# A change to a kernel

A Trainium2 kernel in raw Bass. Each change is traced through the code before it is run; then its result is given, and at the end why.

## The inputs

From the reference program:

~~~python
kernel_name = 'mk_gnn_ffn_d2_gnn_r8_30ad30'
~~~

The reference program's inputs, by name, type and shape:

~~~text
x: float32 [6250, 256]
src: int32 [100000]
dst: int32 [100000]
L0_gnn_W: float32 [256, 256]
L0_gnn_a_l: float32 [1, 4, 64]
L0_gnn_a_r: float32 [1, 4, 64]
L0_ffn_Wr: float32 [256, 8]
L0_ffn_br: float32 [8]
L0_ffn_W1: float32 [8, 256, 512]
L0_ffn_b1: float32 [8, 512]
L0_ffn_W2: float32 [8, 512, 256]
L0_ffn_b2: float32 [8, 256]
L0_ffn_gamma: float32 [256]
L0_ffn_beta: float32 [256]
L1_gnn_W1: float32 [512, 256]
L1_gnn_g1: float32 [512]
L1_gnn_b1: float32 [512]
L1_gnn_W2: float32 [256, 512]
L1_gnn_g2: float32 [256]
L1_gnn_b2: float32 [256]
L1_ffn_gate_w: float32 [256, 8]
L1_ffn_gate_b: float32 [8]
L1_ffn_w1: float32 [8, 256, 1024]
L1_ffn_b1: float32 [8, 1024]
L1_ffn_w2: float32 [8, 1024, 256]
L1_ffn_b2: float32 [8, 256]
~~~

## The kernel

This version passes the check below. Parts that the changes do not touch are left out, as marked.

~~~python
from contextlib import ExitStack
import concourse.bass as bass
from concourse import mybir
ALU = mybir.AluOpType
ACT = mybir.ActivationFunctionType
AX = mybir.AxisListType
F32 = mybir.dt.float32
F16 = mybir.dt.float16
BF16 = mybir.dt.bfloat16
I32 = mybir.dt.int32
P = 128
N = 6250
D = 256
TILES = 49
NP = TILES * P
PADS = NP - N
UNROLL = 7
GROUPS = TILES // UNROLL
# ... lines 19 to 30 left out
ZROW = NP - 1
# ... lines 32 to 34 left out
F1, X1 = 1024, 8
# ... lines 36 to 38 left out
SLOTS = 1024
EPS = 1e-5
# ... lines 41 to 43 left out
def groups(eng, body):
    with eng.Fori(0, GROUPS // 2) as i:
        body(2 * i, 0, i)
        body(2 * i + 1, 1, i)
# ... lines 48 to 54 stand in the diff
    c.pidx = sb("pidx", [P, 1], F32)
    c.ident = sb("ident", [P, P], F32)
    c.ones = sb("ones", [P, P], F32)
    c.below = sb("below", [P, P], F32)
    c.upto = sb("upto", [P, P], F32)
    c.zeros = sb("zeros", [P, EC], F32)
    c.zeros16 = sb("zeros16", [P, HALF], F16)
    c.neghalf = sb("neghalf", [P, UNROLL], F32)
# ... lines 63 to 69 stand in the diff
            nc.gpsimd.iota(c.iota[:, :], [[1, ET]], base=0, channel_multiplier=0,
                           allow_small_or_imprecise_dtypes=True).then_inc(made, 1)
            nc.gpsimd.iota(c.iota16[:, :], [[1, ET]], base=0, channel_multiplier=0,
                           allow_small_or_imprecise_dtypes=True).then_inc(made, 1)
            nc.gpsimd.iota(c.pidx[:, :], [[1, 1]], base=0, channel_multiplier=1,
                           allow_small_or_imprecise_dtypes=True).then_inc(made, 1)
            nc.gpsimd.memset(c.neghalf[:, :], -0.5).then_inc(made, 1)
            nc.gpsimd.memset(c.ones[:, :], 1.0).then_inc(made, 1)
            nc.gpsimd.memset(c.zeros[:, :], 0.0).then_inc(made, 1)
            nc.gpsimd.memset(c.zeros16[:, :], 0.0).then_inc(made, 1)
        @block.vector
        def _(dve):
            dve.wait_ge(made, 7)
            dve.tensor_scalar(c.ident[:, :], c.iota[:, 0:P], c.pidx[:, 0:1], None, ALU.is_equal)
            dve.tensor_scalar(c.valid[:, :], c.pidx[:, :], float(P - PADS), None, ALU.is_lt)
            dve.tensor_scalar(c.below[:, :], c.iota[:, 0:P], c.pidx[:, 0:1], None, ALU.is_gt)
            dve.tensor_scalar(c.upto[:, :], c.iota[:, 0:P], c.pidx[:, 0:1], None, ALU.is_ge)
# ... lines 87 to 100 stand in the diff
def recycle(nc, c):
    nc.clear_and_free_semaphores(c.sems)
    nc.all_engine_barrier()
    c.sems = []
def skewed(eng, stages, total, u):
# ... lines 106 to 109 left out
    with eng.Fori(1, total // u) as i:
        for k in range(u):
            for lag, body in stages:
                body(i * u + (k - lag), (k - lag) % u, i - 1 if k < lag else i)
    for t in range(total, total + max(lag for lag, _ in stages)):
# ... lines 115 to 127 stand in the diff
        {t: sem(f"{s}_{t}") for t in ("dst", "src")}
        for s in ("split counted summed based ended table masked scanned picked gathered_pos usedhit "
                  "pos_whole").split())
# ... lines 131 to 133 left out
    with ExitStack() as ctx:
        sb = lambda name, shape, dt: ctx.enter_context(nc.sbuf_tensor(f"sort_{name}", shape, dt))
        ps = lambda name, shape: ctx.enter_context(nc.psum_tensor(f"sort_{name}", shape, F32))
        keys = {t: sb(f"key_{t}", [EP, EC], I32) for t in ("src", "dst")}
        others = {t: sb(f"oth_{t}", [EP, EC], I32) for t in ("src", "dst")}
# ... lines 139 to 161 left out
        block = ctx.enter_context(nc.Block())
        halves = lambda t: t.rearrange("p (a b) -> p a b", a=2)
        @block.sync
        def _(sp):
# ... lines 166 to 174 stand in the diff
        def _(pool):
            pool.memset(back[:, :, :], 0).then_inc(cleared, 1)
            pool.wait_ge(emptied_table, 16)
            pool.wait_ge(positioned, 3)
            def batch(i, s):
                pool.sem_inc(passed, 1)
                pool.tensor_copy(few[:, s, :, :].rearrange("p b w -> p w b"),
                                 trio[:, :, bass.ds((4 * i + s) * B, B)]).then_inc(copied, 1)
                pool.wait_ge(copied, 4 * i + s + 1)
# ... lines 184 to 190 left out
            with pool.Fori(1, EC // (4 * B)) as i:
# ... lines 192 to 306 left out
        def _(act):
            def pay(t, k, turn):
                act.wait_ge(place_ready, t + 1)
                act.wait_ge(spread, t + 1)
                nc.scalar.activation(l12[:, k, 0, :], lo1[:, k, :], ACT.Copy, scale=pay1[:, bass.ds(t, 1)])
                nc.scalar.activation(l12[:, k, 1, :], lo1[:, k, :], ACT.Copy, scale=pay2[:, bass.ds(t, 1)]
                                     ).then_inc(paid, 1)
            skewed(act, [(0, pay)], EC, U)
# ... lines 315 to 368 left out
def normalise(dve, sem, rooted, g, x, out, st, mean, rstd, var, done=0):
# ... lines 370 to 376 left out
        last = dve.bn_stats(st[:, k, :], x[:, k, :])
# ... lines 378 to 386 left out
    dve.wait_ge(rooted, g + 1)
    for k in range(UNROLL):
        last = dve.tensor_scalar(out[:, k, :], x[:, k, :], mean[:, k:k + 1], rstd[:, k:k + 1], ALU.subtract,
                                 ALU.mult)
# ... lines 391 to 393 left out
def root(pool, c, sem, rooted, passed, g, rstd, var, done=0):
    pool.wait_ge(sem, done + g * LN_STEPS + LN_STEPS - 1)
    pool.sem_inc(passed, 1)
    pool.tensor_tensor(rstd[:, :], var[:, :], c.neghalf[:, :], ALU.pow).then_inc(rooted, 1)
# ... lines 398 to 400 left out
def project_heads(nc, c, W, a_l, a_r):
    c.phase = "heads"
    sem = lambda name: nc_sem(nc, c, name)
    wloaded, rooted, lnstep, normed, turned, xt_made, projected, evac, passed = (
        sem(s) for s in "wloaded rooted lnstep normed turned xt_made projected evac passed".split())
    xin, stored = [sem("xin0"), sem("xin1")], [sem("stored0"), sem("stored1")]
    with ExitStack() as ctx:
        sb = lambda name, shape, dt: ctx.enter_context(nc.sbuf_tensor(f"heads_{name}", shape, dt))
        ps = lambda name, shape: ctx.enter_context(nc.psum_tensor(f"heads_ps_{name}", shape, F32))
# ... lines 410 to 417 left out
        block = ctx.enter_context(nc.Block())
        @block.sync
        def _(sp):
            sp.dma_start(w[:, :, 0:D], W.rearrange("(k p) d -> p k d", p=P)).then_inc(wloaded, 16)
            for j, a in enumerate((a_l, a_r)):
                sp.dma_start(al[:, j, :], a.rearrange("a h d -> a (h d)").broadcast_to([P, D])).then_inc(wloaded, 16)
            def load(g, s, j):
                sp.wait_ge(normed, g + 1)
                sp.dma_start(x[:, s, :, :], rows(c.x0, g, D)).then_inc(xin[s], 16)
            groups(sp, load)
        @block.gpsimd
        def _(pool):
            groups(pool, lambda g, s, j: root(pool, c, lnstep, rooted, passed, g, ln[2], ln[3], done=8))
        @block.vector
        def _(dve):
# ... lines 433 to 445 left out
            base = n[0]
# ... lines 447 to 519 left out
def neighbour_max(nc, c):
    c.phase = "nmax"
    sem = lambda name: nc_sem(nc, c, name)
    copied, passed, no_made, diag_act, diag_dve, summed, reduced, cleared, scanned, picked = (
        sem(s) for s in "copied passed no_made diag_act diag_dve summed reduced cleared scanned picked".split())
    gathered = [sem(f"gathered{k}") for k in range(QUADS)]
    with ExitStack() as ctx:
        sb = lambda name, shape, dt: ctx.enter_context(nc.sbuf_tensor(f"nmax_{name}", shape, dt))
# ... lines 528 to 537 left out
        block = ctx.enter_context(nc.Block())
        @block.gpsimd
        def _(pool):
            gather_rows(pool, c.idx_s, few, c.t_hr, hr, gathered, summed, copied, passed)
# ... lines 542 to 558 left out
        def _(act):
            def diagonal(q, k, turn_):
                act.wait_ge(gathered[k], DONE * turn_ + DONE)
                act.wait_ge(summed, q * QUAD + RING - QUAD)
                for m in range(QUAD):
                    for h in range(3):
                        last = nc.scalar.activation(diag[:, k % 2, m, h, :], c.ident[:, :], ACT.Copy,
                                                    scale=hr[:, QUAD * k + m, h:h + 1])
                last.then_inc(diag_act, 1)
            skewed(act, [(0, diagonal)], ET // QUAD, QUADS)
# ... lines 569 to 605 left out
def attend(nc, c):
    c.phase = "attend"
    W = D + 4
    sem = lambda name: nc_sem(nc, c, name)
    (copied, passed, oh_made, oh_turned, oht_made, looked, scored, exped, weighed_act, weighed_dve, scattered, added,
     step, cleared) = (sem(s) for s in ("copied passed oh_made oh_turned oht_made looked scored exped weighed_act "
                                        "weighed_dve scattered added step cleared").split())
    gathered = [sem(f"gathered{k}") for k in range(QUADS)]
    with ExitStack() as ctx:
        sb = lambda name, shape, dt: ctx.enter_context(nc.sbuf_tensor(f"attend_{name}", shape, dt))
        ps = lambda name, shape: ctx.enter_context(nc.psum_tensor(f"attend_ps_{name}", shape, F32))
        few = sb("few", [P, QUADS, QUAD], I32)
        rows_h = sb("rows", [P, RING, W], F32)
# ... lines 619 to 623 left out
        block = ctx.enter_context(nc.Block())
        seen = lambda k: ps_look[:, k % 2, 0:QUAD * 8].rearrange("p (m e) -> p m e", e=8)
        @block.gpsimd
        def _(pool):
            gather_rows(pool, c.idx_s, few, c.t_h, rows_h, gathered, scattered, copied, passed)
# ... lines 629 to 681 left out
        def _(dve):
            dve.memset(c.acc[:, 0:TILES * W], 0.0).then_inc(cleared, 1)
# ... lines 684 to 720 left out
def close_attention(nc, c):
    c.phase = "close"
    W = D + 4
    sem = lambda name: nc_sem(nc, c, name)
    rooted, lnstep, summed, normed, used, passed, counted, allsummed = (
        sem(s) for s in "rooted lnstep summed normed used passed counted allsummed".split())
    xin, stored = [sem("xin0"), sem("xin1")], [sem("stored0"), sem("stored1")]
    with ExitStack() as ctx:
        sb = lambda name, shape, dt: ctx.enter_context(nc.sbuf_tensor(f"close_{name}", shape, dt))
# ... lines 730 to 733 left out
        block = ctx.enter_context(nc.Block())
        @block.sync
        def _(sp):
            def load(g, s, j):
                sp.wait_ge(summed, g + 1)
                sp.dma_start(x[:, s, :, :], rows(c.x0, g, D)).then_inc(xin[s], 16)
            groups(sp, load)
        @block.gpsimd
        def _(pool):
            groups(pool, lambda g, s, j: root(pool, c, lnstep, rooted, passed, g, ln[2], ln[3]))
        @block.vector
        def _(dve):
            dve.sem_inc(summed, 2)
            def body(g, s, j):
                acc = c.acc[:, bass.ds(g * (UNROLL * W), UNROLL * W)].rearrange("p (k w) -> p k w", w=W)
                att = acc[:, :, 0:D].rearrange("p k (h d) -> p k h d", h=HEADS)
                dve.tensor_scalar(den[:, :, :], acc[:, :, D:W], 1e-30, None, ALU.max).then_inc(counted, 1)
# ... lines 751 to 758 left out
                dve.tensor_tensor(x1[:, s], acc[:, :, 0:D], x[:, s], ALU.add).then_inc(summed, 1)
                dve.wait_ge(summed, g + 3)
                dve.wait_ge(used, g + 1)
# ... lines 762 to 766 left out
            dve.wait_ge(counted, 3 * GROUPS + 1)
        @block.scalar
        def _(act):
            act.sem_inc(stored[0], 32)
            act.sem_inc(stored[1], 32)
            def store(g, s, j):
                act.wait_ge(normed, g + 1)
                act.dma_start(rows(c.x1, g, D), x1[:, s]).then_inc(stored[s], 16)
                act.dma_start(rows(c.xn1, g, D), xn[:, s]).then_inc(stored[s], 16)
            groups(act, store)
            act.wait_ge(stored[0], 32 * 5)
            act.wait_ge(stored[1], 32 * 4)
        @block.tensor
        def _(pe):
            pe.sem_inc(used, 2)
            for b in range(2):
                pe.matmul(pcol[:, b, 0:1], c.zeros[:, 0:P], c.ones[:, 0:1], start=True, stop=False)
            def body(g, s, j):
# ... lines 785 to 789 left out
                last.then_inc(used, 1)
# ... lines 791 to 794 left out
def choose_experts(nc, c, Wr, br):
    c.phase = "choose"
    sem = lambda name: nc_sem(nc, c, name)
    loaded, step, given, expd = (sem(s) for s in "loaded step given expd".split())
    with ExitStack() as ctx:
        sb = lambda name, shape, dt: ctx.enter_context(nc.sbuf_tensor(f"choose_{name}", shape, dt))
        wr, brow = sb("wr", [P, 2, X0], F32), sb("brow", [P, X0], F32)
        mean = sb("mean", [P, 2, P], F32)
# ... lines 803 to 805 left out
        block = ctx.enter_context(nc.Block())
        @block.sync
        def _(sp):
            sp.dma_start(wr[:, :, :], Wr.rearrange("(k p) e -> p k e", p=P)).then_inc(loaded, 16)
            sp.dma_start(brow[:, :], br.rearrange("(a e) -> a e", a=1).broadcast_to([P, X0])).then_inc(loaded, 16)
        @block.tensor
        def _(pe):
            pe.wait_ge(loaded, 32)
            pe.wait_ge(step, 2)
            for b in range(2):
                last = pe.matmul(plog[:, 0:X0], mean[:, b, :], wr[:, b, :], start=(b == 0), stop=(b == 1))
            last.then_inc(given, 1)
        @block.scalar
        def _(act):
            act.wait_ge(expd, 1)
            nc.scalar.activation(e[:, :], v[:, :], ACT.Exp).then_inc(given, 1)
            act.wait_ge(expd, 2)
            nc.scalar.activation(e[:, :], v[:, :], ACT.Exp).then_inc(given, 1)
            act.wait_ge(expd, 3)
            nc.scalar.activation(two[:, 2:3], two[:, 0:1], ACT.Exp).then_inc(given, 1)
# ... lines 826 to 828 left out
            def do(ins):
                ins.then_inc(step, 1)
                n[0] += 1
                dve.wait_ge(step, n[0])
# ... lines 833 to 864 left out
def experts0(nc, c, W1, b1, W2, b2, gamma, beta):
# ... lines 866 to 868 left out
    sem = lambda name: nc_sem(nc, c, name)
    (wloaded, wready, rooted, lnstep, turned, xt_made, hidden, gelued, mixed, emptied, passed, step, out) = (
        sem(s) for s in ("wloaded wready rooted lnstep turned xt_made hidden gelued mixed emptied passed step "
                         "out").split())
    xin, stored = [sem("xin0"), sem("xin1")], [sem("stored0"), sem("stored1")]
    with ExitStack() as ctx:
        sb = lambda name, shape, dt: ctx.enter_context(nc.sbuf_tensor(f"experts0_{name}", shape, dt))
        ps = lambda name, shape: ctx.enter_context(nc.psum_tensor(f"experts0_ps_{name}", shape, F32))
# ... lines 877 to 880 left out
        gam, bet = sb("gam", [P, D], F32), sb("bet", [P, D], F32)
# ... lines 882 to 885 left out
        yo = sb("yo", [P, 2, UNROLL, D], F32)
        ln = ln_buffers(sb)
        pst, psh, psy = ps("t", [P, 2, 512]), ps("h", [P, 2, 512]), ps("y", [P, 2, 512])
        block = ctx.enter_context(nc.Block())
        @block.sync
        def _(sp):
            for m in range(2):
# ... lines 893 to 896 left out
                    sp.dma_start(b1s[:, m, :], b1[bass.ds(e, 1)].rearrange("a (k p) -> p (a k)", p=P)
                                 ).then_inc(wloaded, 16)
# ... lines 899 to 909 stand in the diff
        @block.tensor
        def _(pe):
            pe.sem_inc(hidden, 2)
            pe.wait_ge(wready, 1)
            def body(g, s, j):
                pe.wait_ge(xin[s], 32 * j + 32)
                for k in range(UNROLL):
                    q = (s + k) % 2
                    pe.wait_ge(xt_made, g * UNROLL + k + 1)
                    for b in range(2):
                        last = pe.transpose(pst[:, q, b * P:(b + 1) * P], xn[:, s, k, b * P:(b + 1) * P], c.ident[:, :])
# ... lines 921 to 937 left out
            groups(pe, body)
        @block.scalar
# ... lines 940 to 947 stand in the diff
                for k in range(UNROLL):
                    act.wait_ge(turned, g * UNROLL + k + 1)
# ... lines 950 to 952 left out
                for m in range(4 * FC):
                    f, half = m // 2, m % 2
# ... lines 955 to 965 stand in the diff
            def do(ins):
                ins.then_inc(step, 1)
                n[0] += 1
# ... lines 969 to 975 stand in the diff
                do(dve.tensor_scalar(b2s[:, m, :], b2s[:, m, :], c.share[:, m:m + 1], None, ALU.mult))
            do(dve.tensor_tensor(b2s[:, 0, :], b2s[:, 0, :], b2s[:, 1, :], ALU.add))
            dve.sem_inc(wready, 1)
            base = n[0]
            bias = b2s[:, 0:1, :].broadcast_to([P, UNROLL, D])
            wide = lambda t: t[:, :].unsqueeze(1).broadcast_to([P, UNROLL, D])
            def body(g, s, j):
                dve.wait_ge(xin[s], 32 * j + 32)
                at = base + g * (UNROLL + 4)
# ... lines 985 to 992 left out
                normalise(dve, lnstep, rooted, g, y, yo[:, s], *ln, done=g * LN_STEPS)
                dve.tensor_tensor(yo[:, s], yo[:, s], wide(gam), ALU.mult).then_inc(step, 1)
                dve.wait_ge(step, at + UNROLL + 2)
                dve.tensor_tensor(yo[:, s], yo[:, s], wide(bet), ALU.add).then_inc(step, 1)
                dve.wait_ge(step, at + UNROLL + 3)
                dve.tensor_tensor(yo[:, s], yo[:, s], xr[:, s], ALU.add).then_inc(step, 1)
# ... lines 999 to 1001 left out
def prepare_conv(nc, c):
    c.phase = "prep"
    sem = lambda name: nc_sem(nc, c, name)
    rooted, lnstep, normed, passed, step, powd = (sem(s) for s in "rooted lnstep normed passed step powd".split())
    xin, stored = [sem("xin0"), sem("xin1")], [sem("stored0"), sem("stored1")]
    with ExitStack() as ctx:
        sb = lambda name, shape, dt: ctx.enter_context(nc.sbuf_tensor(f"prep_{name}", shape, dt))
# ... lines 1009 to 1011 left out
        block = ctx.enter_context(nc.Block())
        @block.sync
        def _(sp):
            def load(g, s, j):
                sp.wait_ge(normed, g + 1)
                sp.dma_start(x[:, s], rows(c.x2, g, D)).then_inc(xin[s], 16)
            groups(sp, load)
        @block.gpsimd
        def _(pool):
            pool.wait_ge(step, 2)
            pool.tensor_tensor(c.dis[:, :], c.deg[:, :], half[:, :], ALU.pow).then_inc(powd, 1)
            groups(pool, lambda g, s, j: root(pool, c, lnstep, rooted, passed, g, ln[2], ln[3]))
        @block.scalar
        def _(act):
            act.sem_inc(stored[0], 32)
            act.sem_inc(stored[1], 32)
            def store(g, s, j):
                act.wait_ge(normed, g + 3)
                act.dma_start(rows(c.xn2, g, D), xn[:, s]).then_inc(stored[s], 16)
                act.dma_start(rows(c.t_x, g, D), xs[:, s]).then_inc(stored[s], 16)
            groups(act, store)
            act.wait_ge(stored[0], 32 * 5)
            act.wait_ge(stored[1], 32 * 4)
        @block.vector
        def _(dve):
            dve.sem_inc(normed, 2)
            dve.tensor_scalar(half[:, :], c.zeros[:, 0:TILES], -0.5, None, ALU.add).then_inc(step, 1)
# ... lines 1039 to 1043 left out
            def body(g, s, j):
# ... lines 1045 to 1047 left out
                dis = c.dis[:, bass.ds(g * UNROLL, UNROLL)].unsqueeze(2).broadcast_to([P, UNROLL, D])
                dve.tensor_tensor(xs[:, s], xn[:, s], dis, ALU.mult).then_inc(step, 1)
# ... lines 1050 to 1056 left out
def aggregate(nc, c, tag, table):
    c.phase = tag
    sem = lambda name: nc_sem(nc, c, name)
    copied, passed, oh_made, scattered, added = (sem(s) for s in "copied passed oh_made scattered added".split())
# ... lines 1061 to 1066 left out
        block = ctx.enter_context(nc.Block())
        @block.gpsimd
        def _(pool):
            gather_rows(pool, c.idx_d, few, table, sent, gathered, scattered, copied, passed)
# ... lines 1071 to 1098 left out
def conv_hidden(nc, c, W1t, g1, b1, W2t):
# ... lines 1100 to 1103 left out
    sem = lambda name: nc_sem(nc, c, name)
    (wloaded, scaled, turned, xt_made, hidden, statted, kept, passed, step, rooted, relued, sent, emptied, out) = (
        sem(s) for s in ("wloaded scaled turned xt_made hidden statted kept passed step rooted relued sent emptied "
                         "out").split())
    stored = [sem("stored0"), sem("stored1")]
    with ExitStack() as ctx:
        sb = lambda name, shape, dt: ctx.enter_context(nc.sbuf_tensor(f"conv_{name}", shape, dt))
        ps = lambda name, shape: ctx.enter_context(nc.psum_tensor(f"conv_ps_{name}", shape, F32))
# ... lines 1112 to 1121 left out
        with nc.Block() as block:
            @block.sync
            def _(sp):
                sp.dma_start(w1[:, :, :], W1t.rearrange("(k p) f -> p k f", p=P)).then_inc(wloaded, 16)
                sp.dma_start(w2[:, :, :], W2t.rearrange("(k p) f -> p k f", p=P)).then_inc(wloaded, 16)
                with nc.allow_non_contiguous_dma("norm weights, one element to a partition"):
                    sp.dma_start(gb[:, 0, :], g1.rearrange("(k p) -> p k", p=P)).then_inc(wloaded, 16)
                    sp.dma_start(gb[:, 1, :], b1.rearrange("(k p) -> p k", p=P)).then_inc(wloaded, 16)
                sp.wait_ge(wloaded, 64)
            @block.vector
            def _(dve):
                dve.sem_inc(turned, 14)
                def body(g, s, j):
                    acc = c.acc[:, bass.ds(g * (UNROLL * D), UNROLL * D)].rearrange("p (k d) -> p k d", d=D)
                    dis = c.dis[:, bass.ds(g * UNROLL, UNROLL)].unsqueeze(2).broadcast_to([P, UNROLL, D])
                    dve.wait_ge(turned, g * UNROLL + 14)
                    dve.tensor_tensor(ag[:, :, :], acc, dis, ALU.mult).then_inc(scaled, 1)
# ... lines 1139 to 1162 left out
            def _(pe):
                pe.sem_inc(hidden, 4)
                pe.wait_ge(wloaded, 64)
                def body(g, s, j):
                    pe.wait_ge(scaled, g + 1)
# ... lines 1168 to 1183 left out
        block = ctx.enter_context(nc.Block())
        @block.gpsimd
        def _(pool):
            pool.wait_ge(step, 2)
            pool.tensor_tensor(coef[:, 1, :], coef[:, 0, :], c.neghalf[:, 0:FC], ALU.pow).then_inc(rooted, 1)
        @block.vector
        def _(dve):
            n = [0]
            def do(ins):
                ins.then_inc(step, 1)
                n[0] += 1
                dve.wait_ge(step, n[0])
# ... lines 1196 to 1200 left out
            dve.wait_ge(rooted, 1)
# ... lines 1202 to 1204 left out
            base = n[0]
            def body(g, s, j):
# ... lines 1207 to 1218 left out
                dve.wait_ge(step, base + g * (UNROLL + 1) + UNROLL + 1)
# ... lines 1220 to 1222 left out
        def _(sp):
            sp.sem_inc(stored[0], 16)
            def store(g, s, j):
                sp.wait_ge(out, g + 1)
                sp.dma_start(rows(c.t_x, g, D), ag[:, :, :]).then_inc(stored[0], 16)
            groups(sp, store)
            sp.wait_ge(stored[0], 16 * 8)
        @block.scalar
        def _(act):
            act.wait_ge(step, 5)
            def body(g, s, j):
                act.wait_ge(sent, g * UNROLL + 1)
                for f in range(FC):
                    last = nc.scalar.activation(hid[:, f, :], y1[:, f, bass.ds(g * (UNROLL * P), UNROLL * P)], ACT.Relu,
                                                bias=coef[:, 4, f:f + 1], scale=coef[:, 2, f:f + 1])
                last.then_inc(relued, 1)
            groups(act, body)
# ... lines 1240 to 1251 left out
def close_conv(nc, c, g2, b2, gate_w, gate_b):
    c.phase = "closeconv"
    sem = lambda name: nc_sem(nc, c, name)
    (loaded, scaled, meaned, squared, used, varied, step, rooted, lnstep, passed, normed, turned, xt_made, given,
     taken, done2) = (sem(s) for s in ("loaded scaled meaned squared used varied step rooted lnstep passed normed "
                                       "turned xt_made given taken done2").split())
    xin, stored = [sem("xin0"), sem("xin1")], [sem("stored0"), sem("stored1")]
# ... lines 1259 to 1265 stand in the diff
        ps_m, ps_v = ps("m", [P, 512]), ps("v", [P, 512])
        with nc.Block() as block:
            @block.sync
            def _(sp):
                for t, d in ((gam, g2), (bet, b2), (gb, gate_b)):
                    sp.dma_start(t[:, :], d.rearrange("(a e) -> a e", a=1).broadcast_to([P, d.shape[0]])
                                 ).then_inc(loaded, 16)
                sp.dma_start(gw[:, :, :], gate_w.rearrange("(k p) e -> p k e", p=P)).then_inc(loaded, 16)
                sp.wait_ge(loaded, 64)
# ... lines 1275 to 1287 stand in the diff
                def add_squares(g, s, j):
                    pe.wait_ge(squared, g + 1)
                    for k in range(UNROLL):
                        real = vones if isinstance(g, int) and k == UNROLL - 1 else c.ones
                        last = pe.matmul(ps_v[:, 0:D], real[:, :], sq[:, s, k, :], start=False, stop=False)
# ... lines 1293 to 1302 stand in the diff
                def do(ins):
                    ins.then_inc(step, 1)
# ... lines 1305 to 1336 stand in the diff
        xt = sb("xt", [P, 2, 2, P], F32)
        pst, psg = ps("t", [P, 2, 512]), ps("g", [P, 2, 512])
        block = ctx.enter_context(nc.Block())
        base = 4
        @block.sync
        def _(sp):
            def load(g, s, j):
                sp.wait_ge(normed, g + 1)
                sp.dma_start(xr[:, s], rows(c.x2, g, D)).then_inc(xin[s], 16)
                sp.dma_start(x[:, s], rows(c.xn2, g, D)).then_inc(xin[s], 16)
            groups(sp, load)
        @block.gpsimd
        def _(pool):
            groups(pool, lambda g, s, j: root(pool, c, lnstep, rooted, passed, g + 1, ln[2], ln[3], done=-LN_STEPS))
        @block.vector
        def _(dve):
            dve.sem_inc(normed, 2)
            view = lambda g: c.acc[:, bass.ds(g * (UNROLL * D), UNROLL * D)].rearrange("p (k d) -> p k d", d=D)
            wide = lambda t: t[:, :].unsqueeze(1).broadcast_to([P, UNROLL, D])
            def body(g, s, j):
                at = base + 4 * g
                def do(ins, n):
                    ins.then_inc(step, 1)
                    dve.wait_ge(step, at + n)
# ... lines 1361 to 1363 left out
                do(dve.tensor_tensor(x3[:, s], view(g), wide(gam), ALU.mult), 1)
                do(dve.tensor_tensor(x3[:, s], x3[:, s], wide(bet), ALU.add), 2)
# ... lines 1366 to 1369 left out
                normalise(dve, lnstep, rooted, g + 1, x3[:, s], xn[:, s], *ln, done=g * LN_STEPS)
                dve.sem_inc(normed, 1)
                dve.wait_ge(given, g + 1)
                dve.tensor_tensor(c.logit[:, bass.ds(g * (UNROLL * X1), UNROLL * X1)].rearrange("p (k e) -> p k e", e=X1),
                                  psg[:, s, 0:UNROLL * X1].rearrange("p (k e) -> p k e", e=X1),
                                  gb[:, :].unsqueeze(1).broadcast_to([P, UNROLL, X1]), ALU.add).then_inc(taken, 1)
            groups(dve, body)
            dve.wait_ge(taken, GROUPS)
        @block.scalar
        def _(act):
# ... lines 1380 to 1382 left out
            def body(g, s, j):
                act.wait_ge(normed, g + 3)
                act.dma_start(rows(c.x3, g, D), x3[:, s]).then_inc(stored[s], 16)
                act.dma_start(rows(c.xn3, g, D), xn[:, s]).then_inc(stored[s], 16)
# ... lines 1387 to 1410 left out
def route(nc, c):
    c.phase = "route"
    sem = lambda name: nc_sem(nc, c, name)
    step, given, peed = (sem(s) for s in "step given peed".split())
    T8 = TILES * X1
    with ExitStack() as ctx:
        sb = lambda name, shape, dt: ctx.enter_context(nc.sbuf_tensor(f"route_{name}", shape, dt))
        p, e, oh, inc, tot, before, tmp = (sb(n, [P, T8], F32) for n in "p e oh inc tot before tmp".split())
        mx, sm, pm, idx, pos, kept, to, node = (sb(n, [P, TILES], F32) for n in "mx sm pm idx pos kept to node".split())
        ps1, ps2 = (ctx.enter_context(nc.psum_tensor(f"route_ps{m}", [P, 512], F32)) for m in range(2))
        block = ctx.enter_context(nc.Block())
# ... lines 1422 to 1425 left out
        def _(pool):
            nc.gpsimd.iota(node[:, :], [[P, TILES]], base=0, channel_multiplier=1,
                           allow_small_or_imprecise_dtypes=True).then_inc(peed, 1)
        @block.scalar
        def _(act):
            act.wait_ge(given, 1)
            nc.scalar.activation(e[:, :], p[:, :], ACT.Exp).then_inc(peed, 1)
        @block.tensor
        def _(pe):
            pe.wait_ge(given, 2)
            pe.matmul(ps1[:, 0:T8], c.below[:, :], oh[:, :], start=True, stop=True)
            pe.matmul(ps2[:, 0:T8], c.ones[:, :], oh[:, :], start=True, stop=True).then_inc(peed, 1)
# ... lines 1438 to 1440 left out
            def do(ins):
                ins.then_inc(step, 1)
                n[0] += 1
                dve.wait_ge(step, n[0])
# ... lines 1445 to 1482 left out
def dispatch(nc, c):
    c.phase = "dispatch"
    sem = lambda name: nc_sem(nc, c, name)
    copied, passed, free = (sem(s) for s in "copied passed free".split())
    xin, sent = [sem("xin0"), sem("xin1")], [sem("sent0"), sem("sent1")]
    with ExitStack() as ctx:
        sb = lambda name, shape, dt: ctx.enter_context(nc.sbuf_tensor(f"dispatch_{name}", shape, dt))
        x = sb("x", [P, 2, UNROLL, D], F32)
        few = sb("few", [P, 2, UNROLL], I32)
        block = ctx.enter_context(nc.Block())
        @block.sync
        def _(sp):
            def load(g, s, j):
                sp.wait_ge(free, g + 1)
                sp.dma_start(x[:, s], rows(c.xn3, g, D)).then_inc(xin[s], 16)
            groups(sp, load)
        @block.gpsimd
        def _(pool):
            pool.sem_inc(free, 2)
            def send(g, s, j):
                pool.wait_ge(xin[s], 16 * j + 16)
                pool.sem_inc(passed, 1)
                pool.tensor_copy(few[:, s, :], c.put[:, bass.ds(g * UNROLL, UNROLL)]).then_inc(copied, 1)
                pool.wait_ge(copied, g + 1)
# ... lines 1507 to 1514 left out
def experts1(nc, c, w1, b1, w2, b2):
# ... lines 1516 to 1519 left out
    sem = lambda name: nc_sem(nc, c, name)
    (turned, xt_made, hidden, relued, mixed, emptied, wfree, yfree, passed) = (
        sem(s) for s in "turned xt_made hidden relued mixed emptied wfree yfree passed".split())
    loaded, stored = [sem("loaded0"), sem("loaded1")], [sem("stored0"), sem("stored1")]
    with ExitStack() as ctx:
        sb = lambda name, shape, dt: ctx.enter_context(nc.sbuf_tensor(f"experts1_{name}", shape, dt))
        ps = lambda name, shape: ctx.enter_context(nc.psum_tensor(f"experts1_ps_{name}", shape, F32))
# ... lines 1527 to 1533 left out
        block = ctx.enter_context(nc.Block())
# ... lines 1535 to 1539 left out
        def _(sp):
            def load(e, s, j):
                sp.wait_ge(wfree, e + 1)
                one = bass.ds(e, 1)
                sp.dma_start(x[:, s], c.slots_in[bass.ds(e * SLOTS, SLOTS), :].rearrange("(k p) d -> p k d", p=P)
                             ).then_inc(loaded[s], 16)
                sp.dma_start(w1s[:, s], w1[one].rearrange("a (k p) f -> p (a k) f", p=P)).then_inc(loaded[s], 16)
                sp.dma_start(w2s[:, s], w2[one].rearrange("a (k p) f -> p (a k) f", p=P)).then_inc(loaded[s], 16)
                with nc.allow_non_contiguous_dma("a bias, one element to a partition"):
                    sp.dma_start(b1s[:, s, :], b1[one].rearrange("a (k p) -> p (a k)", p=P)).then_inc(loaded[s], 16)
                sp.dma_start(b2s[:, s, :], b2[one].broadcast_to([P, D])).then_inc(loaded[s], 16)
            experts(sp, load)
# ... lines 1552 to 1614 left out
        def _(pool):
            pool.sem_inc(yfree, 2)
            def store(e, s, j):
                pool.wait_ge(wfree, e + 3)
                pool.sem_inc(passed, 1)
                pool.dma_start(c.slots_out[bass.ds(e * CAP, (TC - 1) * P), :].rearrange("(k p) d -> p k d", p=P),
                               y[:, s, 0:TC - 1, :]).then_inc(stored[s], 16)
                pool.dma_start(c.slots_out[bass.ds(e * CAP + (TC - 1) * P, LASTM), :], y[0:LASTM, s, TC - 1, :]
                               ).then_inc(stored[s], 16)
                pool.wait_ge(stored[s], 32 * j + 32)
                pool.sem_inc(yfree, 1)
            experts(pool, store)
def combine(nc, c, out):
    c.phase = "combine"
    BIG = 3.4028234663852886e38
    sem = lambda name: nc_sem(nc, c, name)
    copied, passed, summed, step = (sem(s) for s in "copied passed summed step".split())
    xin, got, stored = ([sem(f"{n}0"), sem(f"{n}1")] for n in ("xin", "got", "stored"))
    with ExitStack() as ctx:
        sb = lambda name, shape, dt: ctx.enter_context(nc.sbuf_tensor(f"combine_{name}", shape, dt))
# ... lines 1635 to 1638 left out
        block = ctx.enter_context(nc.Block())
        tiles = lambda t, s: t[:, s, :].rearrange("p (k d) -> p k d", d=D)
        @block.sync
        def _(sp):
            def load(g, s, j):
                sp.wait_ge(summed, g + 1)
                sp.dma_start(tiles(x, s), rows(c.x3, g, D)).then_inc(xin[s], 16)
            groups(sp, load)
        @block.gpsimd
        def _(pool):
            def fetch(g, s, j):
                pool.wait_ge(summed, g + 1)
                pool.sem_inc(passed, 1)
                pool.tensor_copy(few[:, s, :], c.take[:, bass.ds(g * UNROLL, UNROLL)]).then_inc(copied, 1)
                pool.wait_ge(copied, g + 1)
# ... lines 1654 to 1667 left out
                def do(ins, n):
                    ins.then_inc(step, 1)
                    dve.wait_ge(step, 8 * g + 3 + n)
# ... lines 1671 to 1686 left out
        def _(act):
            act.sem_inc(stored[0], 16)
            act.sem_inc(stored[1], 16)
            def store(g, s, j):
                act.wait_ge(summed, g + 3)
                if isinstance(g, int):
                    at = g * UNROLL * P
                    full = (N - at) // P
                    act.dma_start(out[at:at + full * P, :].rearrange("(k p) d -> p k d", p=P), tiles(o, s)[:, 0:full]
                                  ).then_inc(stored[s], 16)
                    act.dma_start(out[at + full * P:N, :], tiles(o, s)[0:(N - at) % P, full, :]
                                  ).then_inc(stored[s], 16)
                else:
                    act.dma_start(rows(out, g, D), tiles(o, s)).then_inc(stored[s], 16)
            groups(act, store)
            act.wait_ge(stored[0], 16 * 6)
            act.wait_ge(stored[1], 16 * 4)
def build(nc, a, out):
    c = Ctx()
    with ExitStack() as ctx:
        c.ctx = ctx
        c.phase, c.sems = "setup", []
        dram = lambda name, shape, dt=F32: nc.dram_tensor(name, shape, dt, kind="Internal").ap()
        sb = lambda name, shape, dt: ctx.enter_context(nc.sbuf_tensor(name, shape, dt))
        c.x0, c.x1, c.xn1, c.x2, c.xn2, c.x3, c.xn3, c.t_x = (
            dram(name, [NP, D]) for name in ("x0", "x1", "xn1", "x2", "xn2", "x3", "xn3", "t_x"))
        c.t_h, c.t_hr = dram("t_h", [NP, D + 4]), dram("t_hr", [NP, 4])
# ... lines 1714 to 1720 stand in the diff
        c.logit = sb("logit", [P, TILES * X1], F32)
        c.put, c.take, c.gate = sb("put", [P, TILES], I32), sb("take", [P, TILES], I32), sb("gate", [P, TILES], F32)
        with ExitStack() as att:
# ... lines 1724 to 1730 stand in the diff
            neighbour_max(nc, c)
            attend(nc, c)
# ... lines 1733 to 1737 left out
        with ExitStack() as conv:
            c.acc = conv.enter_context(nc.sbuf_tensor("acc_conv", [P, TILES * D], F32))
# ... lines 1740 to 1749 left out
_INS = ['x', 'src', 'dst', 'L0_gnn_W', 'L0_gnn_a_l', 'L0_gnn_a_r', 'L0_ffn_Wr', 'L0_ffn_br', 'L0_ffn_W1',
# ... lines 1751 to 1754 left out
_OUTS = [((N, D), 'float32')]
# ... lines 1756 to 1775 left out
~~~

## The check

Each version is built for the chip and then run in the instruction-level simulator with its race detector on. The run must end, and the outputs must be finite and agree with the reference within bounds. A version can fail by a data race, a semaphore race, a deadlock, NaN or inf, wrong values, a read of memory that it has not written, or a refusal by the build. The simulator fills memory that was never written with NaN and refuses most reads of bytes that still belong to an earlier tile. The race detector takes semaphore waits and drains, with what follows from them, as order. Queue order serves between TensorE's matmuls and transposes, except in the row-tile case below; on another engine it does not order a compute instruction's write after an earlier compute instruction's read, whatever the distance. It also counts as data races, when nothing orders them, two engines on one PSUM bank and 32-partition quadrant, reads included; two matmuls from different row tiles of one tiling mode into one bank and quadrant; and two Pool instructions in which different Q7 cores both read or both write the same 16 partitions, the cores being counted from each operand's start partition. A wait on an engine's compute instruction covers its earlier compute instructions. Most reads of SBUF or PSUM bytes last written under another tensor's name are refused, padding included.

## Change 1, to the kernel above

~~~diff
--- before.py
+++ after.py
@@ -48,7 +48,7 @@
     body(GROUPS - 1, 0, GROUPS // 2)
 def rows(dram, g, width):
     return dram[bass.ds(g * (UNROLL * P), UNROLL * P), 0:width].rearrange("(k p) d -> p k d", p=P)
-def setup(nc, c, ctx, x):
+def setup(nc, c, ctx):
     sb = lambda name, shape, dt: ctx.enter_context(nc.sbuf_tensor(name, shape, dt))
     c.iota = sb("iota", [P, ET], F32)
     c.iota16 = sb("iota16", [P, ET], F16)
@@ -63,7 +63,6 @@
     c.valid = sb("valid", [P, 1], F32)
     c.headsel = sb("headsel", [4, HEADS, P], F32)
     made = nc_sem(nc, c, "consts_made")
-    copied = nc_sem(nc, c, "x_copied")
     with nc.Block() as block:
         @block.gpsimd
         def _(pool):
@@ -87,14 +86,6 @@
             for h in range(HEADS):
                 dve.tensor_scalar(c.headsel[:, h, :], c.ones[0:4, :], c.pidx[0:4, 0:1], float(h), ALU.mult,
                                   ALU.is_equal)
-        @block.sync
-        def _(sp):
-            sp.dma_start(c.x0[0:N, :], x[:, :]).then_inc(copied, 16)
-            sp.wait_ge(made, 7)
-            sp.dma_start(c.x0[N:NP, :], c.zeros[0:PADS, 0:D]).then_inc(copied, 16)
-            sp.dma_start(c.slots_in[0:X1 * SLOTS, :].rearrange("(p r) d -> p r d", p=P),
-                         c.zeros[:, 0:D].unsqueeze(1).broadcast_to([P, X1 * SLOTS // P, D])).then_inc(copied, 16)
-            sp.wait_ge(copied, 48)
 def nc_sem(nc, c, name):
     c.sems.append(nc.alloc_semaphore(name=f"{c.phase}_{name}"))
     return c.sems[-1]
@@ -115,13 +106,14 @@
         for lag, body in stages:
             if t - lag < total:
                 body(t - lag, (t - lag) % u, (t - lag) // u)
-def sort_edges(nc, c, src, dst):
+def sort_edges(nc, c, x, src, dst):
     c.phase = "sort"
     sem = lambda name: nc_sem(nc, c, name)
     place_ready, onehot, paid, spread, placed, unpacked = (
         sem(s) for s in "place_ready onehot paid spread placed unpacked".split())
     cleared, emptied_table, positioned, copied, passed, returned = (
         sem(s) for s in "cleared emptied_table positioned copied passed returned".split())
+    filled = sem("filled")
     sent = [sem(f"sent{s}") for s in range(4)]
     loaded = {"dst": sem("loaded_dst"), "src": sem("loaded_src")}
     split, counted, summed, based, ended, table, masked, scanned, picked, gathered_pos, usedhit, pos_whole = (
@@ -166,9 +158,14 @@
             for t, (key, other) in (("dst", (dst, src)), ("src", (src, dst))):
                 sp.dma_start(keys[t][:, :], key.rearrange("(p c) -> p c", p=EP)).then_inc(loaded[t], 16)
                 sp.dma_start(others[t][:, :], other.rearrange("(p c) -> p c", p=EP)).then_inc(loaded[t], 16)
+            sp.dma_start(c.x0[0:N, :], x[:, :]).then_inc(filled, 16)
+            sp.dma_start(c.x0[N:NP, :], c.zeros[0:PADS, 0:D]).then_inc(filled, 16)
+            sp.dma_start(c.slots_in[0:X1 * SLOTS, :].rearrange("(p r) d -> p r d", p=P),
+                         c.zeros[:, 0:D].unsqueeze(1).broadcast_to([P, X1 * SLOTS // P, D])).then_inc(filled, 16)
             sp.wait_ge(cleared, 1)
             sp.dma_start(c.slots_dst[:, :].rearrange("(p t) w -> p t w", p=P), back[:, :, :]
                          ).then_inc(emptied_table, 16)
+            sp.wait_ge(filled, 48)
             sp.wait_ge(returned, 1)
             sp.dma_start(back[:, :, :], c.slots_dst[:, :].rearrange("(p t) w -> p t w", p=P)).then_inc(returned, 16)
         @block.gpsimd
@@ -899,11 +896,26 @@
                 sp.dma_start(b2s[:, m, :], b2[bass.ds(e, 1)].broadcast_to([P, D])).then_inc(wloaded, 16)
             for t, d in ((gam, gamma), (bet, beta)):
                 sp.dma_start(t[:, :], d.rearrange("(a e) -> a e", a=1).broadcast_to([P, D])).then_inc(wloaded, 16)
-            def load(g, s, j):
-                sp.wait_ge(out, g + 1)
+            def load(g, s):
                 sp.dma_start(xn[:, s], rows(c.xn1, g, D)).then_inc(xin[s], 16)
                 sp.dma_start(xr[:, s], rows(c.x1, g, D)).then_inc(xin[s], 16)
-            groups(sp, load)
+            def store(g, s):
+                sp.wait_ge(out, g + 1)
+                sp.dma_start(rows(c.x2, g, D), yo[:, s]).then_inc(stored[s], 16)
+            load(0, 0)
+            load(1, 1)
+            sp.sem_inc(stored[0], 16)
+            sp.sem_inc(stored[1], 16)
+            with sp.Fori(0, (GROUPS - 3) // 2) as i:
+                for s in range(2):
+                    store(2 * i + s, s)
+                    load(2 * i + s + 2, s)
+            store(GROUPS - 3, 0)
+            load(GROUPS - 1, 0)
+            store(GROUPS - 2, 1)
+            store(GROUPS - 1, 0)
+            sp.wait_ge(stored[0], 16 * 5)
+            sp.wait_ge(stored[1], 16 * 4)
         @block.gpsimd
         def _(pool):
             groups(pool, lambda g, s, j: root(pool, c, lnstep, rooted, passed, g, ln[2], ln[3]))
@@ -940,8 +952,6 @@
         def _(act):
             act.sem_inc(xt_made, 2)
             act.sem_inc(gelued, 2)
-            act.sem_inc(stored[0], 16)
-            act.sem_inc(stored[1], 16)
             act.wait_ge(wloaded, 160)
             def body(g, s, j):
                 act.wait_ge(hidden, g * (4 * FC) + 2)
@@ -955,11 +965,7 @@
                     act.wait_ge(hidden, g * (4 * FC) + m + 3)
                     nc.scalar.activation(hid[:, f, half * NH:(half + 1) * NH], psh[:, m % 2, 0:NH], ACT.Gelu,
                                          bias=b1s[:, f // FC, f % FC:f % FC + 1]).then_inc(gelued, 1)
-                act.wait_ge(out, g + 3)
-                act.dma_start(rows(c.x2, g, D), yo[:, s]).then_inc(stored[s], 16)
             groups(act, body)
-            act.wait_ge(stored[0], 16 * 5)
-            act.wait_ge(stored[1], 16 * 4)
         @block.vector
         def _(dve):
             n = [0]
@@ -969,7 +975,6 @@
                 dve.wait_ge(step, n[0])
             dve.sem_inc(mixed, 1)
             dve.sem_inc(emptied, 2)
-            dve.sem_inc(out, 2)
             dve.wait_ge(wloaded, 160)
             for m in range(2):
                 do(dve.tensor_scalar(w2[:, m], w2[:, m], c.share[:, m:m + 1], None, ALU.mult))
@@ -1259,7 +1264,8 @@
     with ExitStack() as ctx:
         sb = lambda name, shape, dt: ctx.enter_context(nc.sbuf_tensor(f"closeconv_{name}", shape, dt))
         ps = lambda name, shape: ctx.enter_context(nc.psum_tensor(f"closeconv_ps_{name}", shape, F32))
-        gam, bet, mean, rstd, nh = (sb(n, [P, D], F32) for n in ("gam", "bet", "bmean", "brstd", "nh"))
+        gam, bet, mean, rstd = (sb(n, [P, D], F32) for n in ("gam", "bet", "bmean", "brstd"))
+        vcol = sb("vcol", [P, 4], F32)
         gw, gb = sb("gw", [P, 2, X1], F32), sb("gb", [P, X1], F32)
         vones = sb("vones", [P, P], F32)
         sq = sb("sq", [P, 2, UNROLL, D], F32)
@@ -1275,13 +1281,13 @@
             @block.tensor
             def _(pe):
                 pe.sem_inc(used, 2)
-                pe.wait_ge(step, 2)
+                pe.wait_ge(step, 1)
                 pe.matmul(ps_m[:, 0:D], c.zeros[:, 0:P], c.zeros[:, 0:D], start=True, stop=False)
                 def add(g, s, j):
                     pe.wait_ge(scaled, g + 1)
                     for k in range(UNROLL):
-                        last = pe.matmul(ps_m[:, 0:D], c.ones[:, :], sq[:, s, k, :], start=False, stop=False)
-                    last.then_inc(used, 1)
+                        pe.matmul(ps_m[:, 0:D], c.ones[:, :], c.acc[:, bass.ds((g * UNROLL + k) * D, D)], start=False,
+                                  stop=False)
                 groups(pe, add)
                 pe.matmul(ps_m[:, 0:D], c.zeros[:, 0:P], c.zeros[:, 0:D], start=False, stop=True).then_inc(meaned, 1)
                 pe.matmul(ps_v[:, 0:D], c.zeros[:, 0:P], c.zeros[:, 0:D], start=True, stop=False)
@@ -1293,10 +1299,12 @@
                     last.then_inc(used, 1)
                 groups(pe, add_squares)
                 pe.matmul(ps_v[:, 0:D], c.zeros[:, 0:P], c.zeros[:, 0:D], start=False, stop=True).then_inc(meaned, 1)
+                pe.wait_ge(varied, 2)
+                pe.matmul(ps_m[:, 0:D], c.ones[:, :], rstd[:, :], start=True, stop=True).then_inc(meaned, 1)
             @block.gpsimd
             def _(pool):
                 pool.wait_ge(varied, 1)
-                pool.tensor_tensor(rstd[:, :], mean[:, :], nh[:, :], ALU.pow).then_inc(rooted, 1)
+                pool.tensor_tensor(vcol[:, 2:4], vcol[:, 0:2], c.neghalf[:, 0:2], ALU.pow).then_inc(rooted, 1)
             @block.vector
             def _(dve):
                 n = [0]
@@ -1305,32 +1313,34 @@
                     n[0] += 1
                     dve.wait_ge(step, n[0])
                 do(dve.tensor_scalar(vones[:, :], c.ones[:, :], c.valid[:, 0:1], None, ALU.mult))
-                do(dve.tensor_scalar(nh[:, :], c.zeros[:, 0:D], -0.5, None, ALU.add))
                 view = lambda g: c.acc[:, bass.ds(g * (UNROLL * D), UNROLL * D)].rearrange("p (k d) -> p k d", d=D)
                 def scale(g, s, j):
                     dis = c.dis[:, bass.ds(g * UNROLL, UNROLL)].unsqueeze(2).broadcast_to([P, UNROLL, D])
-                    dve.wait_ge(used, g + 1)
-                    dve.tensor_tensor(sq[:, s], view(g), dis, ALU.mult).then_inc(scaled, 1)
-                    dve.wait_ge(scaled, g + 1)
-                    dve.sem_inc(passed, 1)
-                    dve.tensor_copy(view(g), sq[:, s]).then_inc(done2, 1)
+                    dve.tensor_tensor(view(g), view(g), dis, ALU.mult).then_inc(scaled, 1)
                 groups(dve, scale)
                 dve.wait_ge(meaned, 1)
-                dve.wait_ge(done2, GROUPS)
+                dve.wait_ge(scaled, GROUPS)
                 do(dve.tensor_scalar(mean[:, :], ps_m[:, 0:D], 1.0 / N, None, ALU.mult))
                 wide = mean[:, :].unsqueeze(1).broadcast_to([P, UNROLL, D])
                 def square(g, s, j):
-                    dve.wait_ge(used, g + GROUPS + 1)
+                    dve.wait_ge(used, g + 1)
                     dve.tensor_tensor(view(g), view(g), wide, ALU.subtract).then_inc(done2, 1)
-                    dve.wait_ge(done2, g + GROUPS + 1)
+                    dve.wait_ge(done2, g + 1)
                     dve.tensor_tensor(sq[:, s], view(g), view(g), ALU.mult).then_inc(squared, 1)
                 groups(dve, square)
                 dve.wait_ge(meaned, 2)
                 dve.wait_ge(squared, GROUPS)
-                dve.tensor_scalar(mean[:, :], ps_v[:, 0:D], 1.0 / N, EPS, ALU.mult, ALU.add).then_inc(varied, 1)
+                do(dve.tensor_scalar(mean[:, :], ps_v[:, 0:D], 1.0 / N, EPS, ALU.mult, ALU.add))
+                square_ = lambda t: t[:, :].rearrange("p (b f) -> p b f", b=2)
+                twice = c.ident[:, :].unsqueeze(1).broadcast_to([P, 2, P])
+                do(dve.tensor_tensor(square_(rstd), square_(mean), twice, ALU.mult))
+                dve.tensor_reduce(vcol[:, 0:2], square_(rstd), AX.X, ALU.add).then_inc(varied, 1)
                 dve.wait_ge(rooted, 1)
+                dve.tensor_tensor(square_(rstd), vcol[:, 2:4].unsqueeze(2).broadcast_to([P, 2, P]), twice, ALU.mult
+                                  ).then_inc(varied, 1)
+                dve.wait_ge(meaned, 3)
                 dve.wait_ge(loaded, 64)
-                do(dve.tensor_tensor(gam[:, :], gam[:, :], rstd[:, :], ALU.mult))
+                do(dve.tensor_tensor(gam[:, :], gam[:, :], ps_m[:, 0:D], ALU.mult))
         x, xn, xr = (sb(n, [P, 2, UNROLL, D], F32) for n in ("x", "xn", "xr"))
         x3 = sq
         ln = ln_buffers(sb)
@@ -1714,7 +1724,7 @@
         c.slots_in = dram("slots_in", [X1 * SLOTS + NP, D])
         c.slots_dst = dram("slots_dst", [P * ET, 2], I32)
         c.slots_out = dram("slots_out", [X1 * CAP, D])
-        setup(nc, c, ctx, a["x"])
+        setup(nc, c, ctx)
         c.idx_d, c.loc_d, c.buc_d = sb("idx_d", [P, ET + 4], I32), sb("loc_d", [P, ET], F32), sb("buc_d", [1, PAIRS], I32)
         c.deg, c.dis = sb("deg", [P, TILES], F32), sb("dis", [P, TILES], F32)
         c.colsum, c.share, c.chosen = sb("colsum", [P, 2], F32), sb("share", [P, 2], F32), sb("chosen", [1, 2], I32)
@@ -1724,7 +1734,7 @@
             sa = lambda name, shape, dt: att.enter_context(nc.sbuf_tensor(name, shape, dt))
             c.idx_s, c.loc_s, c.buc_s = sa("idx_s", [P, ET + 4], I32), sa("loc_s", [P, ET], F32), sa("buc_s", [1, PAIRS], I32)
             c.reset_s, c.last_s = sa("reset_s", [P, PAIRS, 2], F32), sa("last_s", [1, TILES], I32)
-            sort_edges(nc, c, a["src"], a["dst"])
+            sort_edges(nc, c, a["x"], a["src"], a["dst"])
             c.hlm = sa("hlm", [P, TILES * 8], F32)
             c.acc = sa("acc_heads", [P, TILES * (D + 4)], F32)
             project_heads(nc, c, a["L0_gnn_W"], a["L0_gnn_a_l"], a["L0_gnn_a_r"])
~~~

### Trace

1. The diff, hunk by hunk.
   - `setup` loses its sync block: the fills of `c.x0` and `c.slots_in`, and semaphore `copied`.
   - `sort_edges` gains `x`, semaphore `filled`, the three fill DMAs on sync and a wait for 48.
   - `experts0` sync: the `yo` stores move in beside the loads. Touches `xn`, `xr`, `yo`, `xin`, `stored`, `out`.
   - `experts0` scalar and vector: the act stores, its `stored` seeds and end waits go, and so does `dve.sem_inc(out, 2)`.
   - `close_conv` buffers: `nh` goes and `vcol` [P, 4] arrives.
   - `close_conv` PE: `step` wait 2 becomes 1, column sums read `c.acc` directly, and a third `meaned` matmul goes into `ps_m`.
   - `close_conv` Pool and DVE: scaling in place, changed `used` and `done2` counts, rstd by way of a diagonal, different `do` calls.
   - `build`: the two call signatures.

2. Fill. Does a DMA read `c.zeros` before its memset lands? The memset is one of seven increments of `made`, and setup's DVE waits `made` 7 inside a Block that closes before sort. The passing code likewise carries `c.ident`, written there by DVE, into PE code of later blocks with no semaphore. The block boundary carries the order. `filled` gets 3 × 16 = 48 and sync waits for 48 before its block ends, so the full count is reached and `project_heads` reads landed bytes. The destination rows 0:N, N:NP and 0:8192 of `slots_in` are disjoint, and none is touched by the printed sort code.

3. `experts0` sync loop, GROUPS = 7. `load(0,0)`, `load(1,1)`, then Fori has (7-3)//2 = 2 trips. Trip 0: store 0, load 2, store 1, load 3. Trip 1: store 2, load 4, store 3, load 5. Tail: store 4, load 6, store 5, store 6. Every group is loaded and stored once, in slot g % 2. Does load g+2 overwrite slot s while it is read? `store` waits `out >= g+1`, and with the seed of 2 removed that means group g is done. The old load of g+2 waited g+3 with the seed, the same point. Closed.

4. `stored`. Sync seeds 16 each. Slot 0 receives stores 0, 2, 4, 6: 16 + 64 = 80 = 16 * 5. Slot 1 receives 1, 3, 5: 16 + 48 = 64 = 16 * 4. Both end waits are reachable. The DVE wait on `stored[s]` is in left-out lines, but the seeds and per-slot totals are the old ones. The seed precedes the first store in sync's own order.

5. Did act's removed `out` wait protect `hid`? Act now enters group g+1 sooner. Its write of `hid` waits `hidden, g*(4*FC)+m+3`, an increment from a PE matmul of the current group, and TensorE matmuls complete in program order, by the Trainium skill's TensorE page. The exact position of the y matmuls lies in left-out lines; the printed lines show no access losing its order.

6. `close_conv`, scaling. DVE multiplies `view(g)` by `dis` in place over identical addresses, with seven disjoint groups. PE waits `scaled, g+1` and reads columns (7g+k)*256: group 0 from 0, group 3 from 5376, group 6 tile 6 at 12288. All lie inside 49*256 = 12544. DVE subtracts in place only after `meaned` 1, which follows all adds, and after `scaled` 7. Closed.

7. `used` and `done2`. `used` starts at 2 and only `add_squares` increments it. Square g waits g+1, so g-2 is finished before `sq[:, s]` is rewritten. `done2` counts once per square and is waited as g+1. Both are consistent with the removed increments.

8. New rstd path. After `meaned` 2, mean becomes `ps_v`/N + EPS. `square_(rstd)` = that times ident; the reduce gives `vcol[p, b]` = var of column 128b+p; `varied` becomes 1. Pool raises `vcol[:, 0:2]` to -0.5 into 2:4 (SBUF only, legal), then `rooted` 1. DVE rebuilds the diagonal, `varied` 2; PE multiplies by ones into `ps_m` with start=True, `meaned` 3; DVE waits 3 and reads `ps_m` as its one PSUM input. Every column sum has one nonzero term, so all partitions receive rstd. Old reads of `ps_m` finished long before. Sound.

9. `step` counts. Old `do` calls in this block: vones 1, nh 2, mean 3, gam 4. New ones: vones 1, mean 2, var 3, diagonal 4, gam 5. PE's `wait_ge(step, 1)` still matches vones. Who else depends on the total? The following block holds `base = 4`, a line the diff does not change, and the semaphore is not cleared between the two blocks, since the old total of 4 matched that constant.

10. Run that block. For g = 0, `at = 4`, with `step` already 5. `do(x3 = view * gam, 1)` issues and will bring it to 6, then waits `step >= 5`, which holds at once. The next instruction, `x3 = x3 + bet`, reads and rewrites `x3[:, s]` while the multiply may be in flight. Its own wait is `>= 6`, met by the multiply alone, so the third step in the left-out lines also starts one completion short. At g = 3, `at = 16` while the true start is 17: the same deficit of one. At g = 6 it is 28 against 29.

11. Does anything else close the gap? The two `do` lines are adjacent, with no other wait between them. The Trainium skill's VectorE page says its drain does not make a same-engine read after write safe. The detector takes waits, and this wait is met by the previous block's gam increment.

12. Weighing. The fills, the `experts0` store move and the diagonal arithmetic hold on the printed lines. The stale `base = 4` leaves the gam multiply and the beta add on `x3` unordered in every group, on every schedule. Increments of `step` come from DVE alone in order, so this shows as two accesses to the same SBUF bytes rather than as an ambiguous semaphore. The forecast is a data race in `close_conv`'s second block.

Verdict before the run: it fails with a data race (chance of passing: 4 in 100).

### Result

The version failed with a data race.

~~~text
RaceCondition: Single-core race (core 0)
READ(closeconv_sq) without proper synchronization with prior op WRITE(closeconv_sq) which is DVE instruction #9072, but this READ is only synchronized with DVE instructions through #9071.
Prior Instruction I-9914 : DVE TensorTensor out=[dt.float32@closeconv_sq_set:[[3584, 128], [1, 1792]]] in=[dt.float32@acc_conv_set:R[DVE_tmp_9919][[12544, 128], [1, 1792]], dt.float32@closeconv_gam_set:[[256, 128], [0, 7], [1, 256]]] op=AluOpType.mult  update:S[closeconv_step]++1
Current Instruction I-9926 : DVE TensorTensor wait:S[closeconv_step]>=R[DVE_tmp_9923] out=[dt.float32@closeconv_sq_set:[[3584, 128], [1, 1792]]] in=[dt.float32@closeconv_sq_set:[[3584, 128], [1, 1792]], dt.float32@closeconv_bet_set:[[256, 128], [0, 7], [1, 256]]] op=AluOpType.add  update:S[closeconv_step]++1
~~~

## Trying a fix

Steps 9 to 11 found this fault. The message's multiply I-9914 writes `closeconv_sq`, which is `x3`, and the add I-9926 reads it under a `closeconv_step` wait that covers DVE only through #9071, not #9072. The first block now makes five `do` calls, so `base` must be 5.

~~~diff
--- before.py
+++ after.py
@@ -1348,5 +1348,5 @@
         pst, psg = ps("t", [P, 2, 512]), ps("g", [P, 2, 512])
         block = ctx.enter_context(nc.Block())
-        base = 4
+        base = 5
         @block.sync
         def _(sp):
~~~

With `base = 5`, each `do` in the second block waits for its own increment: group 0 starts at 5 and group g at 5 + 4g, matching the four steps a group that the old constant fitted. No wait becomes unreachable if the left-out lines use `at` as before. The remaining risk is a second fault hidden by this one, in left-out readers of `step` or in the new order of the `experts0` stores, which the run had already passed. Chance of passing: 88 in 100.

The patched version passed the check.

The run confirms that five is the first block's `step` total and that the second block's waits then close the race; the patched version was not run on a chip. The patch cures the fault, adds no order beyond that of the kernel before the change, and gives up no part of the change. The forecast's remark on `at` rests in part on left-out lines. No other hunk was tested alone.

## Why change 1 failed

A wait for a count orders a read after a write only if the count cannot be reached before that write has completed: it must need the write's own increment or one that is ordered after the write. In the kernel before the change, the fixed start value equalled the first block's total, so each `do` waited for its own instruction.

The VectorE page says that its drain does not make a same-engine read after write safe, and the checker asks for a semaphore wait or an explicit drain between the two. On a chip the harm is unclear: the page measured stale data for a `[P,1]` scalar operand and for a tail read. The multiply and the add here, each over 1792 elements in a partition, were not run on a chip.

The trace in hindsight. The forecast was right. Step 9 decided it by counting the `do` calls against the untouched `base = 4`, and step 10 put the early wait on the pair in the message; its values for groups 0, 3 and 6 hold when recounted. Steps 4 and 5 rested in part on left-out lines, as did the remark in step 10 on the third `x3` operation. The pass of the patched version settles the doubts of steps 4 and 5 for the checker: the fills, the moved `experts0` stores and the diagonal path all stand in it. It does not test the remark on the third `x3` operation, which concerns the version with `base = 4`.

To carry over. When a change adds or removes counted increments on a semaphore that a later block keeps using, recount the total and compare it with every hard-coded start value there, such as `base`, even in lines the diff leaves alone.
